# A change to a kernel

A Trainium2 kernel in raw Bass. Each change is traced through the code before it is run; then its result is given, and at the end why.

## The inputs

The reference program's inputs, by name, type and shape:

~~~text
x: float32 [8, 512, 512]
ctx_512: float32 [8, 64, 128]
L0_xattn_Wq: float32 [512, 512]
L0_xattn_Wkv_expand: float32 [1024, 128]
L0_xattn_Wout: float32 [512, 512]
L0_ffn_router_w: float32 [8, 512]
L0_ffn_wg: float32 [8, 512, 256]
L0_ffn_wu: float32 [8, 512, 256]
L0_ffn_wd: float32 [8, 256, 512]
L0_ffn_sg_w: float32 [512, 256]
L0_ffn_sg_b: float32 [256]
L0_ffn_su_w: float32 [512, 256]
L0_ffn_su_b: float32 [256]
L0_ffn_sd_w: float32 [256, 512]
L0_ffn_sd_b: float32 [512]
~~~

## The kernel

This version passes the check below. Parts that the changes do not touch are left out, as marked.

~~~python
import concourse.bass as bass
from concourse import mybir
from contextlib import ExitStack
F32 = mybir.dt.float32
F16 = mybir.dt.float16
I32 = mybir.dt.int32
U32 = mybir.dt.uint32
ALU = mybir.AluOpType
ACT = mybir.ActivationFunctionType
AX = mybir.AxisListType
P = 128
B, S, H = 8, 512, 512
NH, HD = 16, 32
SK, L = 64, 128
E, I = 8, 256
C = H // P
# ... lines 17 to 19 left out
TPB = S // P
T = B * S // P
TOKENS = T * P
SLOTS = 2 * T + E - 1
VW = HD + 1
ROW = H + E
# ... lines 26 to 37 left out
GU = C * 2 * I
WE = GU + CI * H
# ... lines 40 to 53 left out
VALUE_PAIRS = ((0, 6, 0), (3, 2, 2), (1, 4, 4), (2, 4, 8))
# ... lines 55 to 57 left out
def xattn_moe(nc, x, ctxT, wqT, wkT, wvT, woT, routerT, experts, shared, sh_b, sd_b, out):
    xn_dram = nc.dram_tensor("normed_tokens", [TOKENS, ROW], F32, kind="Internal").ap()
    xT_dram = nc.dram_tensor("normed_turned", [TOKENS, 2 * H], F16, kind="Internal").ap()
    mag_dram = nc.dram_tensor("magnitudes", [E * P * 3], F32, kind="Internal").ap()
    stack = ExitStack()
    with stack:
        def sb(name, shape, dt=F32):
            return stack.enter_context(nc.sbuf_tensor(name, shape, dt))
        def sem(name):
            return stack.enter_context(nc.semaphore(name))
        exp_all = sb("exp_all", [P, WE // 2 + E * WE])
        exp_raw = exp_all[:, WE // 2:]
        w_exp = exp_all[:, 0:E * WE].bitcast(F16).rearrange("p (e v w) -> p e v w", e=E, v=2)
# ... lines 71 to 73 left out
        for n in (B * 2 * SK, 512, 512, C * H, C * H, WE, C * E):
# ... lines 75 to 78 left out
        w_sh = sb("w_sh", [P, 2, WE], F16)
        w_q = sb("w_q", [P, 2, C * H], F16)
        w_o = sb("w_o", [P, 2, C * H], F16)
        w_r = sb("w_r", [P, 2, C * E], F16)
        sizes = (C * B * SK, B * PAIRS * HD, C * HPC * SK, PAIRS * 2 * VW)
        kv_store = sb("kv_store", [P, sum(sizes)])[:, :]
        k_all, v_all, k_bd, v_bd = [kv_store[:, sum(sizes[:n]):sum(sizes[:n + 1])].bitcast(F16) for n in range(4)]
        k_all = k_all.rearrange("p (v c k) -> p v c k", v=2, c=C)
        v_all = v_all.rearrange("p (v b r d) -> p v b r d", v=2, b=B, r=PAIRS)
        k_bd = k_bd.rearrange("p (v c h k) -> p v c h k", v=2, c=C, h=HPC)
        v_bd = v_bd.rearrange("p (v r h w) -> p v r h w", v=2, r=PAIRS, h=2)
        bd_flat = kv_store[:, sum(sizes[:2]):]
        ident = sb("ident", [P, P])
# ... lines 92 to 97 stand in the diff
        maxima = sb("maxima", [P, N_MAG])
        mag_max = sb("mag_max", [MAGS, 2])
        mag_diag = sb("mag_diag", [MAGS, 2, MAGS])
        ones_rows = sb("ones_rows", [MAGS, P])
        pow2 = sb("pow2", [P, N_MAG])
        inv2 = sb("inv2", [P, N_MAG])
        sc = sb("sc", [P, N_SC])
        emag = sb("emag", [P, 3])
        emax = sb("emax", [P, 3])
        epow = sb("epow", [P, E, 2])
        einv = sb("einv", [P, E, 2])
        esc = sb("esc", [P, E, 2])
        x_in = sb("x_in", [P, 4, ROW])
        xn1 = sb("xn1", [P, H])
        xn1T = sb("xn1T", [P, 2, C, P], F16)
        qT = sb("qT", [P, 2, C, P], F16)
        probs = sb("probs", [P, NH, SK])
        probsT = sb("probsT", [P, 2, PAIRS, P], F16)
        attn = sb("attn", [P, NH, HD])
        attnT = sb("attnT", [P, 2, C, P], F16)
        xy = sb("xy", [P, 2, H])
        x1, base = xy[:, 0, :], xy[:, 1, :]
        xn2 = sb("xn2", [P, 2, ROW])
        xn2T = sb("xn2T", [P, 2, C, P], F16)
        silu_g = sb("silu_g", [P, I])
        hid = sb("hid", [P, I])
        hidT = sb("hidT", [P, 4, 2, CI, P], F16)
        xn2p = sb("xn2p", [P, 2, H], F16)
        hid_parts = xn2p[:, :, :].rearrange("p r (v i) -> p r v i", v=2)
# ... lines 127 to 131 left out
        rstd = sb("rstd", [P, 2, 3])
# ... lines 133 to 142 left out
        xn2_flat = xn2[:, :, :].rearrange("p a h -> p (a h)")
# ... lines 144 to 146 left out
        iota_p16 = xn1[:, 3 * P:4 * P].bitcast(F16)[:, 0:P]
        iota_s16 = xn1[:, 3 * P:4 * P].bitcast(F16)[:, P:P + SLOTS]
        probs_flat = probs[:, :, :].rearrange("p h k -> p (h k)")
        QUADS = T // 4
        hot_lo = probs_flat.bitcast(F16).rearrange("p (n k i q) -> p n k i q", n=2, k=2, i=4)
# ... lines 152 to 170 left out
        xgT = [a.rearrange("p (v c q) -> p v c q", v=2, c=C) for a in (
            xn1T[:, :, :, :].rearrange("p v c q -> p (v c q)"), qT[:, :, :, :].rearrange("p v c q -> p (v c q)"),
            probsT_flat[:, 0:8 * P], probsT_flat[:, 8 * P:16 * P])]
        GATE_BANK, UP_BANK, DOWN_BANK, XG_BANK, RANK_BANK, HOT_BANK = (5, 7), (2, 3), (0, 1), (4, 6), 4, 6
# ... lines 175 to 179 left out
        psum = stack.enter_context(nc.psum_tensor("psum", [P, 8, 512], F32))
        def bank(n, k=1):
            return psum[:, n:n + k, :].rearrange("p n w -> p (n w)")
        def flat(t4):
            return t4.rearrange("p c q -> p (c q)")
        waits_met = sem("waits_met")
        ctx_in, wq_in, wo_in, wsh_in, bias_in = [sem(n) for n in ("ctx_in", "wq_in", "wo_in", "wsh_in", "bias_in")]
        const_made, const_ready, kv_zeroed = sem("const_made"), sem("const_ready"), sem("kv_zeroed")
        mags_ready, mags_turned, diag_ready, mags_spread, maxima_read, scale_chain, scales_ready = [sem(n) for n in (
            "mags_ready", "mags_turned", "diag_ready", "mags_spread", "maxima_read", "scale_chain", "scales_ready")]
        wq_hi, wq_split, wo_split, wsh_split = [sem(n) for n in ("wq_hi", "wq_split", "wo_split", "wsh_split")]
        k_mm, k_hi, k_split, v_mm, v_hi, v_split, k_bd_ready, v_bd_ready = [sem(n) for n in (
            "k_mm", "k_hi", "k_split", "v_mm", "v_hi", "v_split", "k_bd_ready", "v_bd_ready")]
        expert_in, e_mags, e_mags_stored, e_mags_back, e_chain, e_scales_ready, piece_hi, piece_split = [
            sem(n) for n in ("expert_in", "e_mags", "e_mags_stored", "e_mags_back", "e_chain", "e_scales_ready",
                             "piece_hi", "piece_split")]
        xa_loaded = [sem(f"xa_loaded{i}") for i in range(2)]
        xr_loaded = [sem(f"xr_loaded{i}") for i in range(2)]
        ln_chain = [sem("ln1_chain"), sem("ln2_chain")]
        ln_var = [sem("ln1_var"), sem("ln2_var")]
        ln_eps = [sem("ln1_eps"), sem("ln2_eps")]
        ln_pow = [sem("ln1_pow"), sem("ln2_pow")]
        ln_rstd = [sem("ln1_rstd"), sem("ln2_rstd")]
        xn1_ready, xn1T_mm, xn1T_hi, xn1T_ready, q_mm, qT_hi, qT_ready = [sem(n) for n in (
            "xn1_ready", "xn1T_mm", "xn1T_hi", "xn1T_ready", "q_mm", "qT_hi", "qT_ready")]
        scores_mm, max_ready, shifted, probs_ready = [sem(n) for n in ("scores_mm", "max_ready", "shifted", "probs_ready")]
        probsT_mm, probsT_hi, probsT_ready, av_mm, recip_ready, attn_ready = [sem(n) for n in (
            "probsT_mm", "probsT_hi", "probsT_ready", "av_mm", "recip_ready", "attn_ready")]
        attnT_mm, attnT_hi, attnT_ready, proj_mm, x1_ready, x1b_ready = [sem(n) for n in (
            "attnT_mm", "attnT_hi", "attnT_ready", "proj_mm", "x1_ready", "x1b_ready")]
        xn2_ready, xn2_hi, xn2_parts, xn2_turned, xT_stored, router_mm, logits_ready, logits_stored, base_stored = [
            sem(n) for n in ("xn2_ready", "xn2_hi", "xn2_parts", "xn2_turned", "xT_stored", "router_mm",
                             "logits_ready", "logits_stored", "base_stored")]
        xn2_stored = [sem(f"xn2_stored{i}") for i in range(2)]
        route_const, route_chain, both_ready, rank_mm = [sem(n) for n in (
            "route_const", "route_chain", "both_ready", "rank_mm")]
        hot_ready, hot_used = sem("hot_ready"), sem("hot_used")
        gather_ready, add_ready, experts_ready, tables_ready = [sem(n) for n in (
            "gather_ready", "add_ready", "experts_ready", "tables_ready")]
        adds_ready, add_turn = sem("adds_ready"), sem("add_turn")
        y_added = [sem(f"y_added{i}") for i in range(2)]
        gathered = [sem(f"gathered{i}") for i in range(4)]
# ... lines 222 to 227 stand in the diff
        wo_scaled, wsh_scaled = sem("wo_scaled"), sem("wsh_scaled")
        hot_at_ready, hot_hi_ready = sem("hot_at_ready"), sem("hot_hi_ready")
        down_mm, y_w_made, y_w_ready, y_ready = [sem(n) for n in (
            "down_mm", "y_w_made", "y_w_ready", "y_ready")]
        def live(tile):
            return not isinstance(tile, int) or 0 <= tile < T
        def wait(eng, semaphore, value):
            if not isinstance(value, int) or value > 0:
                eng.wait_ge(semaphore, value)
        def plain(eng):
            eng.sem_inc(waits_met, 1)
        def over_tiles(eng, step, entry):
            for b in range(3):
                for j in range(TPB):
                    step(b, j)
            with eng.Fori(3, B) as b:
                for j in range(TPB):
                    step(b, j)
            for tile in range(T, T + LAG):
                step(tile // TPB, tile % TPB)
                if tile > T:
                    entry(2 * (tile - T) - 2)
            for n in range(2 * LAG - 3, ENTRIES + 3):
                entry(n)
        def entry_amid(tile, entry):
            if isinstance(tile, int) and tile > T + 1:
                entry(2 * (tile - T) - 3)
        def elive(n):
            return 0 <= n < ENTRIES
# ... lines 257 to 262 stand in the diff
            return None if isinstance(e, int) and not 0 <= e < E else e
        def pieces_at(b, j):
            e = found(b - 3 if j == 0 else b - 2)
            return (None, ()) if e is None or j == 1 else (e, ((4, 5), None, (0, 1), (2, 3))[j])
        def raw_piece(e, k):
            return exp_raw[:, bass.ds(e * WE + k * PIECE, PIECE)]
        def split_piece(e, v, k):
            return w_exp[:, bass.ds(e, 1), v, k * PIECE:(k + 1) * PIECE].rearrange("p o w -> p (o w)")
        def value_banks(n):
            first = VALUE_PAIRS[n][1]
            return (first, 6 if first == 4 else first + 1)
        def value_parts(v, n):
# ... lines 275 to 284 left out
        def _(sp):
            def load_x(tile, j):
                wait(sp, xn1_ready, tile - 1)
                sp.dma_start(x_in[:, j % 2, 0:H], x[bass.ds(tile * P, P), :]).then_inc(xa_loaded[j % 2], 16)
            def load_again(tile, j):
                wait(sp, x1_ready, tile - 1)
                sp.dma_start(x_in[:, 2 + j % 2, 0:H], x[bass.ds(tile * P, P), :]).then_inc(xr_loaded[j % 2], 16)
            def load_expert(e, n):
                start, size = EXPERT_PARTS[n]
                wait(sp, expert_in, 16 * (3 * e + n))
                sp.dma_start(exp_raw[:, bass.ds(e * WE + start, size)],
                             experts[:, bass.ds(e, 1), start:start + size].rearrange("p o w -> p (o w)")
                             ).then_inc(expert_in, 16)
            def to_dram(e):
                sp.wait_ge(e_mags, 3 * (e + 1))
                sp.dma_start(mag_dram[bass.ds(e * P * 3, P * 3)].rearrange("(p n) -> p n", n=3), emag[:, :]
                             ).then_inc(e_mags_stored, 16)
            def from_dram(e):
                sp.wait_ge(e_mags_stored, 16 * (e + 1))
                sp.dma_start(mag_rows[:, :], mag_dram[bass.ds(e * P * 3, P * 3)].partition_broadcast(P)
                             ).then_inc(e_mags_back, 16)
            def step(b, j):
                tile = TPB * b + j
                t3, t5, t6 = tile - 3, tile - 5, tile - 6
# ... lines 309 to 312 left out
                if live(t6):
                    sp.wait_ge(xn2_turned, 16 * (t6 + 1))
                    sp.dma_start(xT_dram[bass.ds(t6 * P, P), :], xn2T[:, :, :, :].rearrange("p v c q -> p (v c q)")
                                 ).then_inc(xT_stored, 16)
                if live(t5):
                    sp.wait_ge(x1b_ready, t5 + 1)
                    sp.dma_start(out[bass.ds(t5 * P, P), :], base).then_inc(base_stored, 16)
                e = found(b)
                if j == 0 and found(b - 2) is not None:
                    from_dram(b - 2)
                if j == 2 and isinstance(b, int) and b == 2:
                    sp.wait_ge(wsh_split, 7)
                    sp.wait_ge(wo_split, 4)
                    sp.wait_ge(wq_split, 2)
                    sp.wait_ge(k_split, 1)
                    sp.wait_ge(v_split, VALUE_PARTS)
                if j >= 2 and e is not None:
                    load_expert(e, j - 2)
                if j == 0 and found(b - 1) is not None:
# ... lines 332 to 341 stand in the diff
                                 logits[:, bass.ds(t6, 1), :].rearrange("p o e -> p (o e)")).then_inc(logits_stored, 16)
                if live(t5):
                    sp.wait_ge(xn2_parts, t5 + 1)
# ... lines 345 to 350 stand in the diff
                if n >= 4:
                    sp.wait_ge(up_mm, n - 3)
                else:
                    sp.wait_ge((q_mm, scores_mm, av_mm, av_mm)[n], T)
                sp.wait_ge(xT_stored, 16 * (n + 1))
                sp.dma_start(xgT[n % 4].rearrange("p v c q -> p (v c q)"), xT_dram[n * P:(n + 1) * P, :]
                             ).then_inc(shared_in[n % 4], 16)
            def load_base(n):
                if n >= Y_RING:
                    sp.wait_ge(y_stored[n % Y_RING], 16 * (n // Y_RING))
                sp.wait_ge(base_stored, 16 * (n + 1))
# ... lines 362 to 384 left out
            for b in range(3):
                for j in range(TPB):
                    step(b, j)
            with sp.Fori(3, B - 1) as b:
                for j in range(TPB):
                    step(b, j)
            for j in range(TPB):
                step(B - 1, j)
            for tile in range(T, T + LAG):
                step(tile // TPB, tile % TPB)
# ... lines 395 to 407 left out
            def turn_hid(t):
                sp.wait_ge(parts_ready, t + 1)
                wait(sp, down_mm, T + t - 3)
# ... lines 411 to 418 left out
                if t < SLOTS:
                    turn_hid(t)
                if t >= 4:
                    pass_turn(t - 1)
        @block.gpsimd
        def _(pool):
            pool.memset(ident[:, :], 0.0).then_inc(const_made, 1)
            pool.memset(too_late[:, :], 0.0).then_inc(const_made, 1)
            pool.memset(minus_half[:, :], -0.5).then_inc(const_made, 1)
            pool.wait_ge(const_made, 3)
            pool.affine_select(out=ident[:, :], in_=ident[:, :], compare_op=ALU.not_equal, fill=1.0, base=0,
# ... lines 430 to 435 stand in the diff
            pool.memset(bd_flat, 0.0).then_inc(kv_zeroed, 1)
            pool.wait_ge(kv_zeroed, 1)
            pool.wait_ge(const_ready, 4)
            for h in range(2):
                pool.memset(v_bd[SK * h:SK * h + SK, 0, :, h, HD:VW], 1.0).then_inc(kv_zeroed, 1)
            pool.wait_ge(kv_zeroed, 3)
            def inv_std(which, tile):
                pool.wait_ge(ln_var[which], tile + 1)
                wait(pool, (xn1_ready, xn2_ready)[which], tile)
                plain(pool)
                pool.tensor_scalar(rstd[:, which, 0:1], moments[:, which, 1:2], EPS, (1.0, X_UP ** -2)[which], ALU.add,
                                   ALU.mult).then_inc(ln_eps[which], 1)
                pool.wait_ge(ln_eps[which], tile + 1)
                pool.tensor_tensor(rstd[:, which, 1:2], rstd[:, which, 0:1], minus_half[:, :],
# ... lines 450 to 452 left out
                pool.tensor_scalar(rstd[:, which, 2:3], moments[:, which, 0:1], -1.0, rstd[:, which, 1:2],
                                   ALU.mult, ALU.mult).then_inc(ln_rstd[which], 1)
            def low_piece(e, k):
                pool.wait_ge(piece_hi, 2 * (e * PIECES + k + 1))
                plain(pool)
                pool.tensor_tensor(split_piece(e, 1, k), piece[:, :], split_piece(e, 0, k),
                                   ALU.subtract).then_inc(piece_split, 1)
            def low_weights(dst, scaled, start, size, done):
                pool.tensor_tensor(dst[:, 1, start:start + size], scaled[:, start:start + size],
                                   dst[:, 0, start:start + size], ALU.subtract).then_inc(done, 1)
            def more_weights(tile):
# ... lines 464 to 470 left out
                if tile == 4:
                    pool.wait_ge(wsh_scaled, 2)
                    low_weights(w_r, r_raw, 0, C * E, wsh_split)
# ... lines 474 to 477 left out
            def batch_keys(b):
                for h in range(HPC):
                    rows = slice(HD * h, HD * h + HD)
                    plain(pool)
                    pool.tensor_copy(k_bd[rows, :, :, h, :], k_all[rows, :, :, bass.ds(b * SK, SK)]).then_inc(k_bd_ready, 1)
                    pool.wait_ge(k_bd_ready, HPC * b + h + 1)
            def batch_values(b):
                for h in range(2):
                    rows = slice(SK * h, SK * h + SK)
                    plain(pool)
                    pool.tensor_copy(v_bd[rows, :, :, h, 0:HD],
                                     v_all[rows, :, bass.ds(b, 1), :, :].rearrange("p v o r d -> p v (o r) d")
                                     ).then_inc(v_bd_ready, 1)
                    pool.wait_ge(v_bd_ready, 2 * b + h + 1)
            def step(b, j):
                tile = TPB * b + j
                t2, t3, t4, t5 = [tile - n for n in range(2, 6)]
# ... lines 495 to 499 left out
                if j == 3 and live(t3) and not (isinstance(t3, int) and t3 == 0):
                    wait(pool, av_mm, t3)
                    if isinstance(t3, int):
                        pool.wait_ge(v_split, VALUE_PARTS)
                    pool.wait_ge(ln_rstd[0], tile + 1)
                    batch_values(b)
                if live(t5):
                    pool.wait_ge(xn2_hi, t5 + 1)
                    if j == 3:
                        wait(pool, v_bd_ready, 2 * (b + 1) if live(t3) else 0)
                    plain(pool)
                    pool.tensor_tensor(xn2p[:, 1, :], xn2[:, (j + 1) % 2, 0:H], xn2p[:, 0, :],
                                       ALU.subtract).then_inc(xn2_parts, 1)
                if pieces:
                    low_piece(e, pieces[0])
                if j == 1 and live(t2 + 1):
                    wait(pool, scores_mm, t2 + 1)
                    if isinstance(b, int) and b == 0:
                        pool.wait_ge(k_split, 1)
                    pool.wait_ge(ln_rstd[0], tile + 1)
                    if live(t5):
                        pool.wait_ge(xn2_parts, t5 + 1)
                    batch_keys(b)
                if live(t4):
                    inv_std(1, t4)
                    pool.wait_ge(x1_ready, t4 + 1)
                    wait(pool, base_stored, 16 * t4)
                    if isinstance(t4, int) and t4 == 0:
                        pool.wait_ge(bias_in, 32)
                    pool.tensor_tensor(base, x1, sd_bias[:, :], ALU.add).then_inc(x1b_ready, 1)
                if len(pieces) > 1:
                    low_piece(e, pieces[1])
            for b in range(3):
                for j in range(TPB):
                    step(b, j)
            with pool.Fori(3, B) as b:
                for j in range(TPB):
                    step(b, j)
            for tile in range(T, T + LAG):
                step(tile // TPB, tile % TPB)
# ... lines 540 to 561 left out
            for i in range(2):
                pool.wait_ge(xn2_stored[i], 16 * T // 2)
            pool.wait_ge(logits_stored, 16 * T)
            def gather(t):
                wait(pool, y_w_ready, t - 3)
                pool.indirect_dma_start(x_in[:, t % 4, :], None, xn_dram,
                                        bass.IndirectOffsetOnAxis(gather_at[:, t:t + 1], 0)
                                        ).then_inc(gathered[t % 4], 16)
            def add(t):
                pool.wait_ge(y_ready, T + t + 1)
                wait(pool, y_added[t % 2], 16 * (t // 2))
                if t in (1, 2):
                    pool.wait_ge(y_added[(t - 1) % 2], 16 * ((t + 1) // 2))
                wait(pool, add_turn, t - 2)
                pool.indirect_dma_start(out, bass.IndirectOffsetOnAxis(add_at[:, t:t + 1], 0),
# ... lines 577 to 590 left out
        def _(act):
            def copy(dst, src, scale, done):
                act.activation(dst, src, ACT.Copy, scale=scale).then_inc(done, 1)
            def high_values(n):
                act.wait_ge(v_mm, n + 1)
                for rows, dst, src in value_parts(0, n):
                    copy(dst, src, sc[rows, S_V:S_V + 1], v_hi)
            def first_weights():
                act.wait_ge(scales_ready, 1)
                for half in range(2):
                    here = slice(half * C * H // 2, (half + 1) * C * H // 2)
                    copy(w_q[:, 0, here], wq_raw[:, here], sc[:, S_TMP:S_TMP + 1], wq_hi)
                act.wait_ge(k_mm, 1)
                copy(k_all[:, 0, :, :].rearrange("p c k -> p (c k)"), bank(0, 4), sc[:, S_K:S_K + 1], k_hi)
                high_values(0)
            def weight_piece(dst, raw, start, size, which, done):
                here = slice(start, start + size)
                copy(dst[:, 0, here], raw[:, here], inv2[:, which:which + 1], done)
                copy(raw[:, here], raw[:, here], inv2[:, which:which + 1], done)
            def more_weights(tile):
# ... lines 611 to 614 left out
                if tile == 3:
                    weight_piece(w_r, r_raw, 0, C * E, M_R, wsh_scaled)
# ... lines 617 to 620 left out
            def turn_first(tile):
                act.wait_ge(xn1T_mm, tile + 1)
                copy(flat(xn1T[:, 0, :, :]), bank(7), X_UP, xn1T_hi)
            def expert_sums(e, n):
                act.wait_ge(expert_in, 16 * (3 * e + n + 1))
                wait(act, e_mags, 3 * e + n)
                if n == 0:
                    wait(act, e_mags_stored, 16 * e)
                start, size = EXPERT_PARTS[n]
                plain(act)
                act.activation(sums_out, exp_raw[:, bass.ds(e * WE + start, size)], (ACT.Square, ACT.Square, ACT.Abs)[n],
                               accum_out=emag[:, n:n + 1]).then_inc(e_mags, 1)
            def high_piece(e, k):
                which = 0 if k < GU // PIECE else 1
                esc_now = esc[:, bass.ds(e, 1), which]
                act.wait_ge(e_scales_ready, e + 1)
                wait(act, piece_split, e * PIECES + k)
                plain(act)
                copy(split_piece(e, 0, k), raw_piece(e, k), esc_now, piece_hi)
                copy(piece[:, :], raw_piece(e, k), esc_now, piece_hi)
            def step(b, j):
                tile = TPB * b + j
                t1, t2, t3, t4, t5, t6 = [tile - n for n in range(1, 7)]
                e, pieces = pieces_at(b, j)
# ... lines 645 to 668 stand in the diff
                    act.wait_ge(ln_rstd[0], tile + 1)
                    act.activation(xn1[:, :], x_in[:, j % 2, 0:H], ACT.Identity, bias=rstd[:, 0, 2:3],
                                   scale=rstd[:, 0, 1:2]).then_inc(xn1_ready, 1)
                if isinstance(t2, int) and t2 == 0:
                    high_values(2)
                if isinstance(tile, int):
                    more_weights(tile)
                if live(t6):
                    act.wait_ge(router_mm, t6 + 1)
                    copy(logits[:, bass.ds(t6, 1), :], psum[:, 6, 0:E], sc[:, S_R:S_R + 1], logits_ready)
                if pieces:
# ... lines 680 to 682 left out
                if measured is not None and j == 1:
                    expert_sums(measured, 0)
                    expert_sums(measured, 1)
                if live(t2):
                    act.wait_ge(shifted, t2 + 1)
                    act.activation(probs[:, :, :], probs[:, :, :], ACT.Exp, scale=sc[:, S_EXP:S_EXP + 1]).then_inc(probs_ready, 1)
                if isinstance(t3, int) and t3 == 0:
                    high_values(3)
                if measured is not None and j == 2:
# ... lines 692 to 697 left out
            def hot_tokens(quad):
                act.wait_ge(hot_at_ready, quad + 1)
                for i in range(4):
                    tok = 4 * quad + i
                    copy(hot_hi[quad % 2][:, :, i, :], hot_hi[quad % 2][:, :, i, :], token_no[:, tok:tok + 1], hot_hi_ready)
            def entry(n):
                m, k = n - 1, n - 2
                t, tm, tk = ranked(n), ranked(m), ranked(k)
                if tk is not None:
                    act.wait_ge(hid_ready, k + 1)
                    if tk >= 2:
                        act.wait_ge(hid_turned[(tk - 2) % 4], 16 * ((tk - 2) // 4 + 1))
# ... lines 710 to 716 stand in the diff
                        act.wait_ge(gate_mm, m + 1)
                        for o in range(CI):
                            ins = act.activation(silu_g[:, o * P:(o + 1) * P], psum[:, GATE_BANK[m % 2], o * P:(o + 1) * P],
                                                 ACT.Silu, bias=sh_bias[:, o:o + 1], scale=sc[:, S_GU:S_GU + 1])
                        ins.then_inc(silu_ready, 1)
                        act.wait_ge(hid_ready, m + 1)
                        wait(act, down_mm, m - 1)
                        copy(flat(hidT[:, m % 2, 0, :, :]), hid[:, :], sc[:, S_HID:S_HID + 1], hidT_hi)
                        if HOT_AT <= n < HOT_AT + QUADS:
                            hot_tokens(n - HOT_AT)
                        if ROUTE_AT <= n < ROUTE_AT + PIECES:
                            high_piece(E - 1, n - ROUTE_AT)
                    else:
                        if tm == 0:
                            act.wait_ge(tables_ready, 1)
                        act.wait_ge(up_mm, m + 1)
                        act.activation(silu_g[:, :], psum[:, GU_BANK[m % 2], 0:I], ACT.Silu, scale=gate_scale_at[:, tm:tm + 1]
                                       ).then_inc(silu_ready, 1)
            over_tiles(act, step, entry)
        @block.vector
        def _(dve):
# ... lines 738 to 744 left out
            def largest(group):
# ... lines 746 to 749 left out
                dve.tensor_scalar(mag_diag[0:n, group - 1, 0:n], ident[0:n, 0:n], mag_max[0:n, group - 1:group], None,
# ... lines 751 to 765 left out
            def low(dst, src, scale, high, done):
                dve.scalar_tensor_tensor(dst, src, scale, high, ALU.mult, ALU.subtract).then_inc(done, 1)
# ... lines 768 to 797 left out
            def first_splits():
                for half in range(2):
                    here = slice(half * C * H // 2, (half + 1) * C * H // 2)
# ... lines 801 to 803 left out
                low(k_all[:, 1, :, :].rearrange("p c k -> p (c k)"), bank(0, 4), col(sc, S_K),
                    k_all[:, 0, :, :].rearrange("p c k -> p (c k)"), k_split)
                low_values(0)
            def turn_first(tile):
                dve.wait_ge(xn1T_hi, tile + 1)
                low(flat(xn1T[:, 1, :, :]), bank(7), X_UP, flat(xn1T[:, 0, :, :]), xn1T_ready)
# ... lines 810 to 832 left out
            def stage_stats(which, src, tile):
                wait(dve, ln_rstd[which], tile)
# ... lines 835 to 839 left out
            def expert_scales(e, n):
                p2 = epow[:, bass.ds(e, 1), :].rearrange("p o n -> p (o n)")
                i2 = einv[:, bass.ds(e, 1), :].rearrange("p o n -> p (o n)")
# ... lines 843 to 862 left out
                if n == 6:
                    dve.tensor_scalar(esc[:, bass.ds(e, 1), :].rearrange("p o n -> p (o n)"), i2, W_UP, None, ALU.mult
                                      ).then_inc(e_scales_ready, 1)
            def step(b, j):
                tile = TPB * b + j
# ... lines 868 to 870 left out
                if live(tile):
                    dve.wait_ge(xa_loaded[j % 2], 16 * (TPB // 2 * b + j // 2 + 1))
                    stage_stats(0, x_in[:, j % 2, 0:H], tile)
                if live(tile):
                    join_stats(0, tile)
                if live(t2):
                    dve.wait_ge(qT_hi, t2 + 1)
                    low(flat(qT[:, 1, :, :]), bank(5), Q_DOWN, flat(qT[:, 0, :, :]), qT_ready)
                if scaled is not None:
                    expert_scales(scaled, 0)
                if live(t4):
                    dve.wait_ge(attnT_hi, t4 + 1)
                    dve.tensor_tensor(flat(attnT[:, 1, :, :]), bank(4), flat(attnT[:, 0, :, :]),
                                      ALU.subtract).then_inc(attnT_ready, 1)
                if scaled is not None:
                    expert_scales(scaled, 1)
                if live(t3):
                    for n in range(2):
                        dve.wait_ge(probsT_hi, 2 * t3 + n + 1)
                        low(probsT_flat[:, 8 * P + 4 * P * n:8 * P + 4 * P * n + 4 * P], bank(n), P_UP,
                            probsT_flat[:, 4 * P * n:4 * P * n + 4 * P], probsT_ready)
                if scaled is not None:
# ... lines 893 to 897 left out
                if scaled is not None:
                    expert_scales(scaled, 3)
                entry_amid(tile, entry)
                if live(t2):
                    dve.wait_ge(scores_mm, t2 + 1)
                    wait(dve, probsT_mm, 2 * t2)
                    scores = bank(2, 2).rearrange("p (h k) -> p h k", k=SK)
                    dve.tensor_reduce(head_max[:, :], scores, AX.X, ALU.max).then_inc(max_ready, 1)
                if scaled is not None:
                    expert_scales(scaled, 4)
                if live(t2):
                    dve.wait_ge(max_ready, t2 + 1)
                    dve.tensor_tensor(probs[:, :, :], scores, head_max[:, :, None].to_broadcast([P, NH, SK]),
                                      ALU.subtract).then_inc(shifted, 1)
# ... lines 912 to 916 left out
                if live(t4):
                    dve.wait_ge(proj_mm, t4 + 1)
                    dve.wait_ge(xr_loaded[j % 2], 16 * (TPB // 2 * b + j // 2 - 1))
                    wait(dve, x1b_ready, t4)
                    wait(dve, xn2_ready, t4)
                    dve.scalar_tensor_tensor(x1, bank(4), col(sc, S_X1), x_in[:, 2 + j % 2, 0:H], ALU.mult,
                                             ALU.add).then_inc(x1_ready, 1)
                    dve.wait_ge(x1_ready, t4 + 1)
                    stage_stats(1, x1, t4)
                if scaled is not None:
# ... lines 927 to 933 left out
                if live(t3):
                    dve.wait_ge(recip_ready, t3 + 1)
                    wait(dve, attnT_mm, t3)
# ... lines 937 to 939 left out
                if scaled is not None:
# ... lines 941 to 989 left out
            def route_ranks():
# ... lines 991 to 994 left out
                then(dve.tensor_tensor(before, cum, totals, ALU.subtract))
                then(dve.tensor_tensor(by_te(rank_all), by_te(rank), by_et(before).rearrange("p e t -> p t e"), ALU.add))
            def route_tiles():
# ... lines 998 to 1000 left out
                then(dve.tensor_tensor(t_before, t_cum, n_tiles, ALU.subtract))
# ... lines 1002 to 1013 left out
            def route_hot(quad):
                if quad == 0:
                    dve.wait_ge(xT_stored, 16 * T)
                wait(dve, hot_used, quad - 1)
# ... lines 1018 to 1025 left out
            def route_indices():
# ... lines 1027 to 1032 left out
                then(dve.tensor_scalar(fl[1], fl[0], 1.0, 0.0, ALU.subtract, ALU.max))
# ... lines 1034 to 1047 left out
            def route_scale(n):
                if n == 0:
                    for i in range(2):
                        dve.wait_ge(xn2_stored[i], 16 * T // 2)
# ... lines 1052 to 1080 left out
                if n == HOT_AT + QUADS + 2:
                    route_experts()
                if n == HOT_AT + QUADS + 3:
                    route_scale(0)
                if n == HOT_AT + QUADS + 4:
                    route_scale(1)
                if n == HOT_AT + QUADS + 5:
                    route_turns()
            def entry(n):
                m, k = n - 1, n - 2
                t, tm, tk = ranked(n), ranked(m), ranked(k)
                if tk is not None:
                    dve.wait_ge(parts_hi, tk + 1)
# ... lines 1094 to 1102 stand in the diff
                    dve.wait_ge(gathered[tm % 4], 16 * (tm // 4 + 1))
                    wait(dve, y_w_ready, tm)
                    dve.scalar_tensor_tensor(y_w_terms[:, :], x_in[:, tm % 4, H:ROW], 1.0, y_scale_at[:, tm, :],
                                             ALU.mult, ALU.mult).then_inc(y_w_made, 1)
                    dve.wait_ge(y_w_made, tm + 1)
                    dve.wait_ge(y_ready, m - 3)
                    dve.tensor_reduce(y_w[:, tm % 4, :], y_w_terms[:, :], AX.X, ALU.add).then_inc(y_w_ready, 1)
                if elive(m):
                    dve.wait_ge(silu_ready, m + 1)
                    dve.wait_ge(up_mm, m + 1)
                    if tm is None:
                        wait(dve, hidT_ready, m)
# ... lines 1115 to 1119 left out
                        ins.then_inc(hid_ready, 1)
                        route(n)
                        dve.wait_ge(hidT_hi, m + 1)
                        low(flat(hidT[:, m % 2, 1, :, :]), hid[:, :], col(sc, S_HID), flat(hidT[:, m % 2, 0, :, :]), hidT_ready)
                    else:
                        if tm == 0:
                            dve.wait_ge(hidT_ready, m)
                        wait(dve, parts_ready, tm)
                        dve.scalar_tensor_tensor(hid[:, :], psum[:, GU_BANK[m % 2], I:2 * I], up_scale_at[:, tm:tm + 1],
                                                 silu_g[:, :], ALU.mult, ALU.mult).then_inc(hid_ready, 1)
                kd = down_at(n)
                if kd is not None:
                    k, tk = kd, ranked(kd)
                    dve.wait_ge(down_mm, k + 1)
                    if tk is None:
                        dve.wait_ge(base_back[k % Y_RING], 16 * (k // Y_RING + 1))
                        dve.scalar_tensor_tensor(y[:, k % Y_RING, :], bank(DOWN_BANK[k % 2]), col(sc, S_BASE),
                                                 y[:, k % Y_RING, :], ALU.mult, ALU.add).then_inc(y_ready, 1)
                    else:
# ... lines 1139 to 1142 left out
                        dve.tensor_scalar(y[:, k % Y_RING, :], bank(DOWN_BANK[k % 2]), y_w[:, tk % 4, :], None, ALU.mult
# ... lines 1144 to 1147 left out
        def _(pe):
            def transposes(dst, src, n, done):
                for c in range(n):
                    last = pe.transpose(dst[:, c * P:(c + 1) * P], src[:, c * P:(c + 1) * P], ident[:, :])
                last.then_inc(done, 1)
            PASSES = ((0, 0), (0, 1), (1, 0))
            def product(dst, lhsT, rhs, n, done=None):
                for c in range(n):
                    for a, z in PASSES:
                        last = pe.matmul(dst, lhsT(a, c), rhs(z, c), start=(c == 0 and a == z == 0),
                                         stop=(c == n - 1 and a == 1))
                if done is not None:
                    last.then_inc(done, 1)
# ... lines 1161 to 1164 left out
            def turn_magnitudes(group):
                a, z = GROUPS[group - 1]
                pe.wait_ge(mags_ready, z)
                pe.transpose(psum[0:z - a, MAG_BANK[group - 1], 0:P], mags[:, a:z], ident[:, :]).then_inc(mags_turned, 1)
# ... lines 1169 to 1174 left out
            def values(n):
                for i in range(2):
                    last = pe.matmul(bank(value_banks(n)[i]), ctx_sb[:, 2 * VALUE_PAIRS[n][0] + i, :, :].rearrange(
                        "p d k -> p (d k)"), wv_sb, start=True, stop=True)
                last.then_inc(v_mm, 1)
            def first_products():
                pe.wait_ge(ctx_in, 4 * 16)
                for c in range(C):
                    last = pe.matmul(psum[:, c, :].rearrange("p (b k) -> p b k", b=B), wk_sb[:, c * P:(c + 1) * P],
                                     ctx_sb[:, :, 0, :], start=True, stop=True)
                last.then_inc(k_mm, 1)
                turn_magnitudes(1)
                spread_magnitudes(1)
                pe.wait_ge(scales_ready, 1)
                values(0)
            def turn_first(tile):
                if isinstance(tile, int) and tile == 1:
                    pe.wait_ge(v_split, 2)
                pe.wait_ge(xn1_ready, tile + 1)
# ... lines 1194 to 1199 stand in the diff
                        for a, z in PASSES:
                            last = pe.matmul(dst[:, o * P:(o + 1) * P], weights(a, c, o), xT[:, z, c, :],
                                             start=(c == 0 and a == z == 0), stop=(c == C - 1 and a == 1))
                last.then_inc(done, 1)
            def step(b, j):
                tile = TPB * b + j
                t1, t2, t3, t4, t5, t6 = [tile - n for n in range(1, 7)]
                if live(t2):
                    pe.wait_ge(xn1T_ready, t2 + 1)
                    wait(pe, qT_ready, t2)
                    if isinstance(b, int) and (b, j) == (1, 2):
# ... lines 1211 to 1213 left out
                    turned(bank(5), xn1T, lambda v, c, o: w_q[:, v, c * H + o * P:c * H + (o + 1) * P], C, q_mm)
                if live(t4):
                    pe.wait_ge(attn_ready, t4 + 1)
                    wait(pe, x1_ready, t4)
                    if isinstance(t4, int) and t4 == 0:
                        pe.wait_ge(v_split, VALUE_PARTS)
                    transposes(bank(4), attn_flat, C, attnT_mm)
                if live(t3):
                    pe.wait_ge(probs_ready, t3 + 1)
                    wait(pe, attn_ready, t3)
                    for n in range(2):
                        transposes(bank(n), probs_flat[:, 4 * P * n:4 * P * n + 4 * P], PAIRS // 2, probsT_mm)
# ... lines 1226 to 1232 left out
                if live(t2):
# ... lines 1234 to 1236 left out
                    wait(pe, shifted, t2)
                    if j == 2:
                        pe.wait_ge(k_bd_ready, HPC * (b + 1))
                    for c in range(C):
                        dst = psum[:, 2 + c // 2, (c % 2) * 2 * P:(c % 2) * 2 * P + 2 * P]
                        for a, z in PASSES:
                            last = pe.matmul(dst, qT[:, a, c, :], k_bd[:, z, c, :, :].rearrange("p h k -> p (h k)"),
                                             start=(a == z == 0 and (j != 2 or c % 2 == 0)), stop=(a == 1 and j != 2))
                        if j == 2 and c % 2 == 1:
                            last = pe.matmul(bank(2 + c // 2).rearrange("p (h k) -> p h k", k=SK), ident16[:, :],
                                             too_late[:, None, :].to_broadcast([P, 2 * HPC, SK]), start=False, stop=True)
                    last.then_inc(scores_mm, 1)
# ... lines 1249 to 1253 left out
                if live(t6):
                    pe.wait_ge(xn2_turned, 16 * (t6 + 1))
                    wait(pe, logits_ready, t6)
                    if isinstance(t6, int) and t6 == 0:
                        pe.wait_ge(wsh_split, 1)
                    product(psum[:, 6, 0:E], chunks(xn2T), columns(w_r, E), C, router_mm)
                if live(t4):
# ... lines 1261 to 1263 left out
                    product(bank(4), chunks(attnT), columns(w_o, H), C, proj_mm)
                if isinstance(b, int) and (b, j) == (1, 1):
                    spread_magnitudes(2)
                if live(t3):
# ... lines 1268 to 1270 left out
                    for r in range(PAIRS):
                        dst = psum[:, r // 4, (r % 4) * 2 * VW:(r % 4 + 1) * 2 * VW]
                        for a, z in PASSES:
                            last = pe.matmul(dst, probsT[:, a, r, :], v_bd[:, z, r, :, :].rearrange("p h w -> p (h w)"),
                                             start=(a == z == 0), stop=(a == 1))
                    last.then_inc(av_mm, 1)
# ... lines 1277 to 1285 left out
            def hot(quad):
# ... lines 1287 to 1289 left out
                for k in range(2):
                    for i in range(4):
                        last = pe.matmul(psum[:, HOT_BANK, half * SLOTS:(half + 1) * SLOTS], hot_lo[:, n, k, i, :],
                                         hot_hi[n][:, k, i, :], start=(quad % (QUADS // 2) == k == i == 0),
                                         stop=(quad % (QUADS // 2) == QUADS // 2 - 1 and (k, i) == (1, 3)))
                last.then_inc(hot_used, 1)
            expert_now = [None] * 4
            def expert_at(t):
                return pe.value_load(expert_of[0:1, t:t + 1], min_val=0, max_val=E - 1)
            def expert_part(e, v, first, size):
                return w_exp[:, bass.ds(e, 1), v, first:first + size].rearrange("p o w -> p (o w)")
            def entry(n):
                m, k = n - 1, n - 2
                t, tm, tk = ranked(n), ranked(m), ranked(k)
                if n == ROUTE_AT + 4:
                    rank()
                if HOT_AT + 2 <= n < HOT_AT + 2 + QUADS:
# ... lines 1307 to 1314 stand in the diff
                        if m == 0:
                            pe.wait_ge(wsh_split, 7)
                        pe.wait_ge(shared_in[m % 4], 16 * (m // 4 + 1))
                        turned(bank(GATE_BANK[m % 2]), xgT[m % 4],
                               lambda v, c, o: w_sh[:, v, c * 2 * I + o * P:c * 2 * I + (o + 1) * P], CI, gate_mm)
# ... lines 1320 to 1325 stand in the diff
                                lambda v, c: expert_part(e, v, c * 2 * I, 2 * I), C, up_mm)
                k = down_at(n)
                if k is not None:
                    tk = ranked(k)
                    if tk is None:
                        pe.wait_ge(hidT_ready, k + 1)
                    else:
                        pe.wait_ge(hid_turned[tk % 4], 16 * (tk // 4 + 1))
                    wait(pe, y_ready, k - 1)
                    if k < 2:
                        pe.wait_ge(attn_ready, T)
                    if tk is None:
                        product(bank(DOWN_BANK[k % 2]), chunks(hidT[:, k % 2]), columns(w_sh, H, GU), CI, down_mm)
                    else:
                        e = expert_now[tk % 4]
                        product(bank(DOWN_BANK[k % 2]), chunks(hidT[:, tk % 4]),
                                lambda v, c: expert_part(e, v, GU + c * H, H), CI, down_mm)
                if t is not None:
# ... lines 1344 to 1348 left out
def kernel(**inputs):
# ... lines 1350 to 1360 left out
    arrays = {
        "x": a["x"].reshape(TOKENS, H),
        "ctxT": a["ctx_512"].transpose(2, 0, 1),
        "wqT": rows(a["L0_xattn_Wq"].T).reshape(P, -1),
        "wkT": wkv[:H].T,
        "wvT": wkv[H:].T,
# ... lines 1367 to 1376 left out
    out = nc.dram_tensor("out", [TOKENS, H], F32, kind="ExternalOutput").ap()
    xattn_moe(nc, *args, out)
    r = run(nc, [arrays], core_ids=[0])
    return r.results[0]["out"].reshape(B, S, H)
~~~

## The check

Each version is built for the chip and then run in the instruction-level simulator with its race detector on. The run must end, and the outputs must be finite and agree with the reference within bounds. A version can fail by a data race, a semaphore race, a deadlock, NaN or inf, wrong values, a read of memory that it has not written, or a refusal by the build. The simulator fills memory that was never written with NaN and refuses most reads of bytes that still belong to an earlier tile.

## Change 1, to the kernel above

~~~diff
--- before.py
+++ after.py
@@ -92,6 +92,7 @@
         sh_bias = sb("sh_bias", [P, 4])
         sd_bias = sb("sd_bias", [P, H])
         ident16 = sb("ident16", [P, P], mybir.dt.bfloat16)
+        ident_h = sb("ident_h", [P, P], F16)
         too_late = sb("too_late", [P, SK], mybir.dt.bfloat16)
         minus_half = sb("minus_half", [P, 1])
         mags = sb("mags", [P, N_MAG])
@@ -222,6 +223,7 @@
         shared_in = [sem(f"shared_in{i}") for i in range(4)]
         base_back = [sem(f"base_back{i}") for i in range(Y_RING)]
         y_stored = [sem(f"y_stored{i}") for i in range(Y_RING)]
+        ident_h_made = sem("ident_h_made")
         xg_mm, xgT_hi, xgT_ready, gate_mm, up_mm, silu_ready, hid_ready, hidT_hi, hidT_ready = [
             sem(n) for n in ("xg_mm", "xgT_hi", "xgT_ready", "gate_mm", "up_mm", "silu_ready", "hid_ready", "hidT_hi", "hidT_ready")]
         parts_hi, parts_ready, hid_turned = sem("parts_hi"), sem("parts_ready"), [sem(f"hid_turned{i}") for i in range(4)]
@@ -257,6 +259,8 @@
         def down_at(n):
             k = n - 2 if n - 2 < T else n - 3
             return k if 0 <= k < ENTRIES and not (k == T - 1 and n == T + 2) else None
+        def xg_turned(t):
+            return bank(XG_BANK[t % 2]).bitcast(F16)
         def ranked(n):
             return n - T if T <= n < ENTRIES else None
         def found(e):
@@ -332,10 +336,6 @@
                     load_expert(b - 1, 2)
                 if j == 3 and found(b - 1) is not None:
                     to_dram(b - 1)
-                if live(t5):
-                    sp.wait_ge(xn2_ready, t5 + 1)
-                    sp.dma_start(xn_dram[bass.ds(t5 * P, P), 0:H], xn2[:, (j + 1) % 2, 0:H]
-                                 ).then_inc(xn2_stored[(j + 1) % 2], 16)
                 if live(t6):
                     sp.wait_ge(logits_ready, t6 + 1)
                     sp.dma_start(xn_dram[bass.ds(t6 * P, P), H:ROW],
@@ -345,6 +345,8 @@
                     wait(sp, router_mm, t5)
                     wait(sp, xT_stored, 16 * t5)
                     plain(sp)
+                    sp.dma_start(xn_dram[bass.ds(t5 * P, P), 0:H], xn2p[:, :, :].rearrange("p v h -> p (v h)").bitcast(F32)
+                                 ).then_inc(xn2_stored[(j + 1) % 2], 16)
                     sp.dma_start_transpose(xn2T[:, :, :, :].rearrange("p v c q -> p (v c) q"),
                                            xn2p[:, :, :].rearrange("p v h -> p (v h)")).then_inc(xn2_turned, 16)
             def load_shared(n):
@@ -430,6 +432,7 @@
                                pattern=[[-1, P]], channel_multiplier=1).then_inc(const_ready, 1)
             pool.wait_ge(const_ready, 1)
             pool.tensor_copy(ident16[:, :], ident[:, :]).then_inc(const_ready, 1)
+            pool.tensor_copy(ident_h[:, :], ident[:, :]).then_inc(ident_h_made, 1)
             pool.affine_select(out=too_late[:, :], in_=too_late[:, :], compare_op=ALU.is_ge, fill=MASKED, base=0,
                                pattern=[[-1, SK]], channel_multiplier=1).then_inc(const_ready, 1)
             pool.memset(ones_rows[:, :], 1.0).then_inc(const_ready, 1)
@@ -645,24 +648,25 @@
                 if live(t2):
                     act.wait_ge(q_mm, t2 + 1)
                     copy(flat(qT[:, 0, :, :]), bank(5), Q_DOWN, qT_hi)
-                if live(t5):
-                    act.wait_ge(ln_rstd[1], t5 + 1)
-                    wait(act, xn2_stored[(j + 1) % 2], 16 * (TPB // 2 * b + (j - 5) // 2))
-                    act.activation(xn2[:, (j + 1) % 2, 0:H], x1, ACT.Identity, bias=rstd[:, 1, 2:3],
-                                   scale=rstd[:, 1, 1:2]).then_inc(xn2_ready, 1)
                 if live(t4):
                     act.wait_ge(attnT_mm, t4 + 1)
                     copy(flat(attnT[:, 0, :, :]), bank(4), 1.0, attnT_hi)
-                if live(t5):
-                    act.wait_ge(xn2_ready, t5 + 1)
-                    wait(act, xn2_turned, 16 * t5)
-                    copy(xn2p[:, 0, :], xn2[:, (j + 1) % 2, 0:H], 1.0, xn2_hi)
                 if live(t3):
                     for n in range(2):
                         act.wait_ge(probsT_mm, 2 * t3 + n + 1)
                         copy(probsT_flat[:, 4 * P * n:4 * P * n + 4 * P], bank(n), P_UP, probsT_hi)
                 if live(t1) and not (isinstance(t1, int) and t1 == 0):
                     turn_first(t1)
+                if live(t5):
+                    act.wait_ge(ln_rstd[1], t5 + 1)
+                    wait(act, xn2_parts, t5 - 1)
+                    act.activation(xn2[:, (j + 1) % 2, 0:H], x1, ACT.Identity, bias=rstd[:, 1, 2:3],
+                                   scale=rstd[:, 1, 1:2]).then_inc(xn2_ready, 1)
+                if live(t5):
+                    act.wait_ge(xn2_ready, t5 + 1)
+                    wait(act, xn2_turned, 16 * t5)
+                    wait(act, xn2_stored[j % 2], 16 * (TPB // 2 * b + j // 2 - 2))
+                    copy(xn2p[:, 0, :], xn2[:, (j + 1) % 2, 0:H], 1.0, xn2_hi)
                 if isinstance(t2, int) and t2 == 0:
                     high_values(1)
                 if live(tile):
@@ -710,7 +714,7 @@
                     copy(hid_parts[:, tk % 2, 0, :], hid[:, :], 1.0, parts_hi)
                 if t is not None:
                     act.wait_ge(xg_mm, t + 1)
-                    copy(flat(xgT[n % 4][:, 0, :, :]), bank(XG_BANK[t % 2]), 1.0, xgT_hi)
+                    copy(flat(xgT[n % 4][:, 0, :, :]), xg_turned(t)[:, 0:H], 1.0, xgT_hi)
                 if elive(m):
                     wait(act, hid_ready, m)
                     if tm is None:
@@ -1094,9 +1098,8 @@
                     dve.tensor_tensor(hid_parts[:, tk % 2, 1, :], hid[:, :], hid_parts[:, tk % 2, 0, :], ALU.subtract
                                       ).then_inc(parts_ready, 1)
                 if t is not None:
-                    dve.wait_ge(xgT_hi, t + 1)
-                    dve.tensor_tensor(flat(xgT[n % 4][:, 1, :, :]), bank(XG_BANK[t % 2]), flat(xgT[n % 4][:, 0, :, :]),
-                                      ALU.subtract).then_inc(xgT_ready, 1)
+                    dve.wait_ge(xg_mm, t + 1)
+                    dve.tensor_copy(flat(xgT[n % 4][:, 1, :, :]), xg_turned(t)[:, H:2 * H]).then_inc(xgT_ready, 1)
                 if tm is not None:
                     if tm == 0:
                         dve.wait_ge(tables_ready, 1)
@@ -1194,6 +1197,7 @@
                 wait(pe, xn1T_ready, tile)
                 transposes(bank(7), xn1[:, :], C, xn1T_mm)
             pe.wait_ge(const_ready, 4)
+            pe.wait_ge(ident_h_made, 1)
             def turned(dst, xT, weights, n, done):
                 for o in range(n):
                     for c in range(C):
@@ -1307,8 +1311,12 @@
                     hot(n - HOT_AT - 2)
                 if t is not None:
                     pe.wait_ge(gathered[t % 4], 16 * (t // 4 + 1))
+                    wait(pe, xgT_hi, t - 1)
                     wait(pe, xgT_ready, t - 1)
-                    transposes(bank(XG_BANK[t % 2]), x_in[:, t % 4, :], C, xg_mm)
+                    rows16 = x_in[:, t % 4, 0:H].bitcast(F16)
+                    for c in range(2 * C):
+                        last = pe.transpose(xg_turned(t)[:, c * P:(c + 1) * P], rows16[:, c * P:(c + 1) * P], ident_h[:, :])
+                    last.then_inc(xg_mm, 1)
                 if elive(m):
                     wait(pe, hid_ready, m - 1)
                     if tm is None:
@@ -1320,6 +1328,7 @@
                         turned(bank(UP_BANK[m % 2]), xgT[m % 4],
                                lambda v, c, o: w_sh[:, v, c * 2 * I + I + o * P:c * 2 * I + I + (o + 1) * P], CI, up_mm)
                     else:
+                        pe.wait_ge(xgT_hi, tm + 1)
                         pe.wait_ge(xgT_ready, tm + 1)
                         e = expert_now[tm % 4]
                         product(bank(GU_BANK[m % 2]), chunks(xgT[m % 4]),
~~~

### Trace

1. The diff, hunk by hunk.
- `ident_h`: [P,P] F16, 256 B per partition. `ident_h_made`: a new semaphore.
- `xg_turned(t)`: an F16 view of bank `XG_BANK[t % 2]`, (4, 6).
- SP: the store of `xn2` to `xn_dram` goes, with its wait on `xn2_ready`. A store of `xn2p`, read as F32, comes before the transpose DMA.
- Pool: copies `ident` to `ident_h`.
- ACT: the `xn2` and `xn2p` blocks move after the probsT copies and `turn_first`. They wait on `xn2_parts` and `xn2_stored[j % 2]`.
- ACT entry: copies `xg_turned(t)[:, 0:H]`. DVE entry: waits on `xg_mm` instead of `xgT_hi` and copies `[:, H:2H]`.
- PE: waits once on `ident_h_made`, does eight F16 transposes, and gains waits on `xgT_hi` before the transposes and before the expert product.

2. `ident_h`. Pool writes it after `const_ready` 1, when `ident` is complete. PE waits for `ident_h_made` 1 before any use. The increment goes to its own semaphore, so the `const_ready` total of 4 is unchanged. Growth is 256 B, and the full space total cannot be formed from the printed lines.

3. Shapes of the new store. `xn2p` is [P,2,512] F16, which is 1024 halves or 512 F32 words, against `xn_dram[..., 0:H]` of 512 words. Both sides are F32, so the SP queue casts nothing. Could a pair of halves form an F32 NaN? That needs an upper half of at least 0x7F80, while finite F16 stops at 0x7BFF. It cannot occur with finite parts.

4. Is `xn2p` overwritten while its store still reads it? For t5 the ACT waits on `xn2_stored[j % 2]` for `16 * (2b + j//2 - 2)`. The previous tile is 4b+j-6, of parity j%2, and the number of tiles of that parity up to it is 2b + j//2 - 2. With b=1, j=2 (t5=1) the value is 16, one store of tile 0. With b=2, j=0 (t5=3) it is 32 on semaphore 0, tiles 0 and 2. At t5=0 (b=1, j=1) the value is 0 and is skipped. The last tile T-1=31 has b=9, j=0 and value 256, which is 16 tiles of parity 0. Each semaphore has one transfer in flight at these waits. Pool writes half 1 after `xn2_hi`, so it inherits the wait.

5. Is `xn2` overwritten too early? The slot was last used by tile t5-2. Its readers are now the ACT copy and the Pool subtract, and `wait(act, xn2_parts, t5 - 1)` covers both, since Pool itself waits for `xn2_hi`. The old DMA reader is gone. What went with the removed block is SP's wait on `xn2_ready`. SP still waits for `xn2_parts` t5+1, which comes later in the same chain.

6. Does the ACT move create a cycle? ACT now waits for `probsT_mm` and `xn1T_mm` before normalising t5. The printed PE waits ahead of probsT ask for `xn1T_ready` t2+1, `qT_ready` t2, `probs_ready`, `attn_ready` t3 and `x1_ready` t4, and at t4=0 `v_split`, all made in the previous step. DVE waits on `xn2_ready` t4 only before x1, after its probsT work. SP's parts for t5 need `router_mm` t5, previous tile again. The position of PE's `turn_first` is left out; no printed line makes a loop.

7. `hid_parts` aliases `xn2p`. Its first write by ACT is at tk=0, n=T+2. At n=T ACT waited for `xg_mm` 1, which follows `gathered[0]`, which follows Pool's waits for both `xn2_stored` semaphores at 256. The stores are finished.

8. The gathered row holds hi in halves 0..511 and lo in 512..1023. Transposes c=0..3 write columns 0..511, c=4..7 write 512..1023: 1024 halves, exactly the 2048-byte bank. Input, identity and output are all F16. The Trainium skill (PSUM page) states that 2-byte transposes write pairs as aligned words and clear the bank's bits; every run here is even and aligned, and nothing accumulates in it. VectorE and ScalarE may read F16 from PSUM.

9. Reuse of the XG bank by PE. For t the bank was used at t-2, and both waits ask for t-1, so ACT's and DVE's reads of t-2 are both done. The expert product waits for both at tm+1, so both halves of `xgT` are written. DVE's write of v=1 follows `xg_mm` t+1, later on PE than the product of entry n-4, so old readers are finished.

10. The two reads of one bank. What orders them? At t=0, `pe` increments `xg_mm` to 1 with the eighth transpose. ACT runs `act.wait_ge(xg_mm, t + 1)` and reads bank 4, bytes 0..1023 on all 128 partitions. DVE runs `dve.wait_ge(xg_mm, t + 1)` and reads bank 4, bytes 1024..2047 on the same partitions. The replaced line was `dve.wait_ge(xgT_hi, t + 1)`, which put DVE after ACT.

11. Could another wait order step 10? DVE's tk branch waits for `parts_hi`, ACT's copy before its own `xg_mm` wait, so that gives nothing after ACT's read. At t=0 there is no tk branch. DVE's `silu_ready` wait stands after its bank read. ACT's `wait(act, hid_ready, m)` stands after ACT's read. No printed wait separates the pair, and at t=1 bank 6 shows the same pattern.

12. Do disjoint columns and read against read excuse it? The PSUM page of the Trainium skill says they do not: ScalarE-read with VectorE-read on the same bank and quadrant raised a collision in every measured run, disjoint columns included, and returned wrong data. The remaining printed code keeps this order elsewhere: `qT_hi` before DVE reads bank 5, `attnT_hi` for bank 4, `probsT_hi` per bank, and `silu_ready` before DVE reads the other half of the GU bank.

13. Weighing. The storage, counts, layout and bit handling all close. The fault is the pair of unordered ACT and DVE reads of bank 4 or 6 released by the same `xg_mm` increment, at every ranked entry from n=T. Both engines can start on the same event. The forecast is a PSUM bank conflict at the first ranked tile; the residual doubt is whether the detector counts two reads.

Verdict before the run: it fails with a data race (chance of passing: 24 in 100).

### Result

The version failed with a data race.

~~~text
PsumBankConflict: PSUM bank conflict (core 0): Activation READ(psum) and the earlier DVE READ(psum) both use PSUM bank 4, partitions 0-31, and nothing orders them: the earlier instruction is DVE instruction #760 and engine Activation is only synchronized with DVE instructions through #757.
Prior Instruction I-6347 : DVE TensorCopy wait:S[xg_mm]>=1 out=[dt.float16@xn1T_set+512:[[1024, 128], [1, 512]]] in=[dt.float16@psum_set+4608:[[8192, 128], [1, 512]]]  update:S[xgT_ready]++1
Current Instruction I-4471 : ACT Activation wait:S[xg_mm]>=1 out=[dt.float16@xn1T_set:[[1024, 128], [1, 512]]] in=[dt.float16@psum_set+4096:[[8192, 128], [1, 512]], 0, 1, 0] func=ActivationFunctionType.Copy  update:S[xgT_hi]++1
~~~

## Trying a fix

Step 10 found this fault. DVE's TensorCopy (#760, psum_set+4608) and the Activation (psum_set+4096) both wait only for `xg_mm` >= 1; ACT's known DVE progress ends at #757. DVE's read must again follow ACT's through `xgT_hi`, which already implies `xg_mm`.

~~~diff
--- before.py
+++ after.py
@@ -1099,5 +1099,5 @@
                                       ).then_inc(parts_ready, 1)
                 if t is not None:
-                    dve.wait_ge(xg_mm, t + 1)
+                    dve.wait_ge(xgT_hi, t + 1)
                     dve.tensor_copy(flat(xgT[n % 4][:, 1, :, :]), xg_turned(t)[:, H:2 * H]).then_inc(xgT_ready, 1)
                 if tm is not None:
~~~

ACT increments `xgT_hi` when its read ends, so DVE's read of bank 4 or 6 follows it at every ranked entry. PE waits for both engines before reusing a bank. ACT's copy stands before its wait on `hid_ready`, as in the passing kernel, so no cycle is expected. No count or space changes. The stores and tile loop ran before the message; the later entries and the final values remain unproved. Chance of passing: 88 in 100.

The patched version passed the check.

The pass confirms that ordering DVE's read after ACT's is enough in the simulator; the patched version was not run on a chip. It cures the fault and keeps the F16 transposes, giving up only the overlap of the two reads. "must again follow ACT's" is too strong: ACT could wait on `xgT_ready` instead. PE's added waits on `xgT_hi` are now redundant, since `xgT_ready` implies them. The try's "stands before its wait on `hid_ready`" holds only for the wait in the `elive(m)` branch: from n=T+2 on, the `tk` branch waits for `hid_ready` k+1 before the copy. DVE makes that count in entry n-1, before its own read in entry n, so it closes no cycle.

## Why change 1 failed

The PSUM page of the Trainium skill gives the rule: two engines must not access one bank and quadrant together, reads against reads and disjoint columns included. Before the change, DVE's wait on ACT's finished copy kept the two reads apart.

A chip is at risk as well (this kernel not run there). The skill page reports error 1004 and mostly wrong data for readers that overlap in time.

The trace in hindsight. The forecast was right. Steps 10 and 11 decided it, and step 12 supplied the rule for disjoint columns. The result settles step 13's doubt "whether the detector counts two reads": it does. The `xn2_stored` values recount correctly: 0, 16, 32 and 256 at t5 = 0, 1, 3 and 31. Step 6 rests partly on left-out lines, since the place of PE's `turn_first` call is not printed; the patched version ran to its end, so no deadlock lay there.

To carry over. When a change replaces a wait on another engine's PSUM read with a wait on the producing matmul or transpose, check whether ScalarE and VectorE can now read the same bank and quadrant together. Disjoint columns and read against read are no excuse.
